# A change to a kernel

A Trainium2 kernel in raw Bass. Each change is traced through the code before it is run; then its result is given, and at the end why.

## The inputs

From the reference program:

~~~python
kernel_name = 'mk_conv_seq_d2_conv_nchw128_r2_482877'
~~~

The reference program's inputs, by name, type and shape:

~~~text
x: float32 [8, 64, 64, 64]
L0_conv_k_td: float32 [9, 64, 64]
L0_conv_k_dt: float32 [9, 64, 64]
L0_conv_k_lr: float32 [9, 64, 64]
L0_conv_k_rl: float32 [9, 64, 64]
L1_conv_gn1_w: float32 [64]
L1_conv_gn1_b: float32 [64]
L1_conv_w_qkv: float32 [384, 64]
L1_conv_w_out: float32 [64, 128]
L1_conv_gn2_w: float32 [64]
L1_conv_gn2_b: float32 [64]
~~~

## The kernel

This version passes the check below. Parts that the changes do not touch are left out, as marked.

~~~python
import numpy as np
import concourse.bass as bass
from concourse import mybir
from contextlib import ExitStack
F32 = mybir.dt.float32
F16 = mybir.dt.float16
ALU = mybir.AluOpType
ACT = mybir.ActivationFunctionType
B, C, H, W = 8, 64, 64, 64
KW = 9
P = 2 * C
J = W // 2
HALO = 2
TAPS = 2 * HALO + 1
ROW = B * J
STEPS = H - 1
GROUPS = 2
GB = B // GROUPS
SLOTS = 3
LOW_SCALE = 256.0
PROJ_SCALE = 2.0
BODY = 9
LONG_BODY = 21
RAW_ROWS = 7
RAW_SLOTS = 3
RAW_FIRST = 2
RAW_B = RAW_ROWS * W + 2
assert H == W and STEPS % BODY == 0 and LONG_BODY == RAW_ROWS * RAW_SLOTS and STEPS % LONG_BODY == 0
HEADS, DH = 4, 32
assert HEADS * DH == P
NW = W * J
CHUNK = 512
NCHUNK = NW // CHUNK
UNITS = 2 * NCHUNK
KBANKS = NW // 2 // P
EPS_GN, EPS_ATTN = 1e-5, 1e-6
SUBS = 4
SUB = CHUNK // SUBS
HALVES = slice(0, J // 2), slice(J // 2, J)
BLOCKS = STEPS // BODY
FIRST, REST = slice(0, 2), slice(2, B)
TAP_ORDER = (HALO, 0, 1, 3, 4)
def columns(d):
    off = d - HALO
    return slice(max(0, -off), J - max(0, off)), slice(max(0, off), J + min(0, off))
def constants():
    p = np.arange(P)
    head = p // DH
    group = (p % C) // 2
    row = np.arange(SUBS * DH)
    places = SUBS * head[:, None] + (row // DH)[None, :] == (row % DH)[None, :]
    sub, to = np.divmod(np.arange(SUBS * P), P)
    back = (p % DH)[:, None] == (SUBS * head[to] + sub)[None, :]
    return np.concatenate([np.eye(P), head[:, None] == head[None, :], (group[:, None] == group[None, :]) / 4.0,
                           places, back], axis=1).astype(np.float32)
def build(nc, x, k_td, k_dt, k_lr, k_rl, gn1_w, gn1_b, w_qkv, w_out, gn2_w, gn2_b, consts, out):
    with ExitStack() as ctx:
        def sb(name, shape, dt=F32):
            return ctx.enter_context(nc.sbuf_tensor(name, shape, dt))
        def sem(name):
            return ctx.enter_context(nc.semaphore(name))
# ... lines 62 to 69 left out
        rows_h = sb("rows_h", [P, H, B, J])
        cols_w = sb("cols_w", [P, W * B * J])
        bank = [ctx.enter_context(nc.psum_tensor(f"bank{n}", [P, 512], F32)) for n in range(8)]
        conv = ((bank[0], bank[4], bank[6]), (bank[1], bank[5], bank[7]))
        key_ps, tok_ps, acc_ps, query_ps, small_ps, out_ps = bank[0:2], bank[2], bank[3], bank[4:6], bank[6], bank[7]
# ... lines 75 to 81 left out
        qp = flat_h[:, 0:2 * UNITS * CHUNK].rearrange("p (r u n) -> p r u n", r=2, u=UNITS)
        recip_b = flat_h[:, 2 * UNITS * CHUNK:3 * UNITS * CHUNK].rearrange("p (u n) -> p u n", u=UNITS)
        proj = flat_h[:, 3 * UNITS * CHUNK:3 * UNITS * CHUNK + 2 * NW].rearrange("p (r n) -> p r n", r=2)
# ... lines 85 to 87 left out
        kp = sb("kp", [P, 4, 512])
        ex = sb("ex", [P, 4, 512])
        fin = sb("fin", [P, J, W])
        fin_tail = recip_b.rearrange("p u n -> p (u n)").rearrange("p (c j w) -> p c j w", c=2, j=J)
        back_to_heads = scan_rows[:, 0:SUBS * P].rearrange("p (s n) -> p s n", s=SUBS)
        back_ps = (key_ps[0], key_ps[1], query_ps[0], query_ps[1], acc_ps, key_ps[0], key_ps[1], query_ps[0])
        last_den_ps = (small_ps, acc_ps)
        last_ps = (out_ps, tok_ps, query_ps[1], acc_ps)
        cst = sb("cst", [P, 3 * P + SUBS * DH])
        ident, same_head, group_mean, head_of = (cst[:, 0:P], cst[:, P:2 * P], cst[:, 2 * P:3 * P],
                                                 cst[:, 3 * P:3 * P + SUBS * DH])
        ones = sb("ones", [P, DH])
        row_of_ones = sb("row_of_ones", [P, 512], F16)
# ... lines 101 to 123 left out
        den_w = sb("den_w", [P, SUBS * DH])
        kv = sb("kv", [P, P])
        mix = sb("mix", [P, C])
# ... lines 127 to 158 left out
        yn_ready, tok_done, tok_ready = sem("yn_ready"), sem("tok_done"), sem("tok_ready")
        key_done, key_exp, kp_ready, acc_used = sem("key_done"), sem("key_exp"), sem("kp_ready"), sem("acc_used")
        query_done, query_exp, qp_ready = sem("query_done"), sem("query_exp"), sem("qp_ready")
        acc_read, small_done, small_read = sem("acc_read"), sem("small_done"), sem("small_read")
        recip_ready, normed, norm2 = sem("recip_ready"), sem("normed"), sem("norm2")
        bounced = sem("bounced")
        passed = sem("passed")
        var_ready, scale_ready = sem("var_ready"), sem("scale_ready")
        recip_sent = [sem(f"recip_sent{m}") for m in range(2)]
        normed_last, back_loaded, back_done = sem("normed_last"), sem("back_loaded"), sem("back_done")
        tail_done, tail_read = sem("tail_done"), sem("tail_read")
        last_stated = sem("last_stated")
        last_out, last_read, last_sum, last_affine = (sem("last_out"), sem("last_read"), sem("last_sum"),
                                                      sem("last_affine"))
        last_ready = [sem(f"last_ready{h}") for h in range(2)]
        proj_done, proj_read = sem("proj_done"), sem("proj_read")
        affine_ready, affine_done, fin_ready = sem("affine_ready"), sem("affine_done"), sem("fin_ready")
        def at_least(eng, s, n):
            if not isinstance(n, int) or n > 0:
                eng.wait_ge(s, n)
        def settled(eng):
            eng.sem_inc(passed, 1)
        def load_weights(eng, s, k):
            for pi, po, tap, pair in ((0, 0, 0, 0), (1, 1, 0, 0), (1, 0, 1, 0), (0, 1, 1, 1)):
                n = TAPS - tap
                eng.dma_start(wts[pi * C:(pi + 1) * C, s, pair:pair + n, po * C:(po + 1) * C],
                              k[tap:KW:2, :, :].rearrange("t i o -> i t o")).then_inc(wts_loaded[s], 16)
        def split_weights(eng, k):
            eng.wait_ge(wts_loaded[k], 64)
            eng.wait_ge(blanked, 1)
            eng.tensor_copy(w_high[:, k], wts[:, k]).then_inc(w_high_ready[k], 1)
            eng.wait_ge(w_high_ready[k], 1)
            eng.tensor_tensor(wts[:, k], wts[:, k], w_high[:, k], ALU.subtract).then_inc(w_high_ready[k], 1)
            eng.wait_ge(w_high_ready[k], 2)
            eng.tensor_scalar(w_low[:, k], wts[:, k], LOW_SCALE, None, ALU.mult).then_inc(w_low_ready[k], 1)
        def small_step(b, n):
            if isinstance(b, int):
                return n + 1 if b == 1 else 6 * b - 8 + (n - 3 if b == B + 1 else n + 1)
            return b * 6 + (n - 7)
        def chunk_of(i):
            return slice(i * CHUNK, (i + 1) * CHUNK)
        def has_next(b, cur):
            return cur and not (isinstance(b, int) and b == B - 1)
        def low_of(eng, b, par):
            at_least(eng, high_part, b + 1)
            eng.tensor_tensor(split[:, par, 1], yn[:, par], split[:, par, 0], ALU.subtract).then_inc(low_part, 1)
        def batches(eng, body):
            for b in (0, 1):
                body(b, b % 2, True, b >= 1, False)
            with eng.Fori(0, (B - 4) // 2) as n:
                for i in range(2):
                    body(n * 2 + (2 + i), i, True, True, True)
            for b in (B - 2, B - 1):
                body(b, b % 2, True, True, True)
        def one_head(m, h):
            src = bounce[m, SUBS * h:SUBS * (h + 1), :]
            return bass.AP(tensor=src.tensor, offset=src.offset, ap=[[0, DH], [DH * SUB, UNITS // 2], [1, CHUNK]])
        bounce = nc.dram_tensor("bounce", (2, P, SUB), F32).ap()
        block = ctx.enter_context(nc.Block())
        @block.sync
        def _(sp):
            sp.dma_start(row0[0:C, :, 1:1 + W], x[:, :, 0, :].rearrange("b c w -> c b w")).then_inc(row0_loaded, 16)
            sp.dma_start(row0[C:P, :, 0:W], x[:, :, 0, :].rearrange("b c w -> c b w")).then_inc(row0_loaded, 16)
            def load_raw(n, first, last, loaded):
                s, h0 = n % RAW_SLOTS, 1 + n * RAW_ROWS
                for half in range(2):
                    at = 1 - half
                    sp.dma_start(raw[half * C:(half + 1) * C, s, :, at + first * W:at + last * W],
                                 x[:, :, h0 + first:h0 + last, :].rearrange("b c h w -> c b (h w)")).then_inc(loaded, 16)
# ... lines 228 to 243 left out
            for n, v in enumerate((gn1_w, gn1_b, gn2_w, gn2_b)):
                for d in range(2):
                    sp.dma_start(norm[d * C:(d + 1) * C, n:n + 1], v.rearrange("(c a) -> c a", a=1))\
                      .then_inc(norm_loaded, 16)
            def broadcast(c, m):
                at_least(sp, recip_ready, 2 * c + m + 1)
                settled(sp)
                at_least(sp, recip_sent[m], 64 * c)
                settled(sp)
                sp.dma_start(bounce[m], recip[:, m, :]).then_inc(bounced, 16)
                at_least(sp, bounced, 16 * (2 * c + m + 1))
                settled(sp)
                at_least(sp, normed, UNITS * c)
                for h in range(HEADS):
                    sp.dma_start(recip_b[h * DH:(h + 1) * DH, 4 * m:4 * m + 4, :], one_head(m, h))\
                      .then_inc(recip_sent[m], 16)
            def store(c, rows, fin=fin, sides=(0, 1)):
                for d in sides:
                    dst = out[bass.ds(c, 1), :, :, :] if not isinstance(c, int) else out[c:c + 1]
                    dst = dst.rearrange("o c (j d) w -> d (o c) j w", d=2)[d]
                    sp.dma_start(dst[:, rows, :], fin[d * C:(d + 1) * C, rows, :]).then_inc(stored, 16)
# ... lines 265 to 267 left out
            sp.dma_start(back_to_heads, consts[:, 3 * P + SUBS * DH:].rearrange("p (s n) -> p s n", s=SUBS))\
              .then_inc(back_loaded, 16)
            with sp.Fori(0, (B - 4) // 2) as n:
                for i in range(2):
                    c = n * 2 + (2 + i)
                    for m in range(2):
                        broadcast(c, m)
                    at_least(sp, fin_ready, n * 2 + (i + 2))
                    settled(sp)
                    store(n * 2 + i, slice(0, J))
            for m in range(2):
                broadcast(B - 2, m)
            sp.wait_ge(fin_ready, B - 2)
            store(B - 4, slice(0, J))
            sp.wait_ge(fin_ready, B - 1)
            store(B - 3, slice(0, J))
            for h, rows in enumerate(HALVES):
                sp.wait_ge(fin_ready, B + h)
# ... lines 286 to 291 left out
        def _(pool):
# ... lines 293 to 295 left out
            nc.gpsimd.memset(row_of_ones[:], 1.0)
            nc.gpsimd.memset(first_rows[:], 0.0).then_inc(cleared, 1)
            pool.wait_ge(cleared, 1)
            for d in range(2):
                nc.gpsimd.memset(first_rows[d * C:d * C + 1, :], 1.0).then_inc(cleared, 1)
            pool.wait_ge(cleared, 3)
            nc.gpsimd.memset(minus_one[:], -1.0)
            nc.gpsimd.memset(part[:], 1.0 / DH)
            nc.gpsimd.memset(half[:], -0.5).then_inc(zeroed, 1)
            for k in range(1, 4):
                split_weights(pool, k)
            def scale_of(images, var, ready):
                pool.wait_ge(var, 1)
                nc.gpsimd.tensor_tensor(scale1[:, images], dev[:, images], half[:, images], ALU.pow).then_inc(ready, 1)
                pool.wait_ge(ready, 1)
                nc.gpsimd.tensor_scalar(scale1[:, images], scale1[:, images], norm[:, 0:1], 1.0 / PROJ_SCALE, ALU.mult,
                                        ALU.mult).then_inc(ready, 1)
            scale_of(FIRST, var_ready, scale_ready)
            scale_of(REST, rest_var_ready, rest_scale_ready)
            def normalise_units(b, par, m):
                at_least(pool, recip_sent[m], 64 * b)
                for u in range(4 * m, 4 * m + 4):
                    nc.gpsimd.tensor_tensor(qp[:, 1 - par, u, :], qp[:, 1 - par, u, :], recip_b[:, u, :],
                                            ALU.mult).then_inc(normed, 1)
            def scale_of_output(b, par):
                nc.gpsimd.tensor_tensor(scale2[:, par:par + 1], dev2[:, 1:2], half[:, 0:1], ALU.pow)\
                    .then_inc(scale_ready, 1)
                at_least(pool, scale_ready, 2 * b - 1)
                settled(pool)
                nc.gpsimd.tensor_scalar(scale2[:, par:par + 1], scale2[:, par:par + 1], norm[:, 2:3], None,
                                        ALU.mult).then_inc(scale_ready, 1)
            def scale_and_shift(b, par):
                scale_of_output(b, par)
                at_least(pool, scale_ready, 2 * b)
                settled(pool)
                nc.gpsimd.tensor_scalar(shift2[:, par:par + 1], dev2[:, 3:4], scale2[:, par:par + 1],
                                        norm[:, 3:4], ALU.mult, ALU.add).then_inc(affine_ready, 1)
            def iteration(b, par, cur, prev, pp):
                if prev:
                    normalise_units(b, par, 0)
                if pp:
                    at_least(pool, small_read, small_step(b, 5))
                    scale_and_shift(b, par)
                if prev:
                    normalise_units(b, par, 1)
                if pp:
                    at_least(pool, affine_done, b - 1)
                    at_least(pool, stored, b * 32 - 63)
                    nc.gpsimd.tensor_tensor(
                        fin[:, :, :].rearrange("p j w -> p w j"),
# ... lines 346 to 349 left out
            def residual(q):
                pool.wait_ge(affine_done, B - 1 + q // 2)
                rows = slice(q * J // 4, (q + 1) * J // 4)
                last = nc.gpsimd.tensor_tensor(
                    fin_tail[:, 0, rows, :].rearrange("p j w -> p w j"),
                    proj[:, 0, :].rearrange("p (w j) -> p w j", j=J)[:, :, rows], cols[:, :, B - 2, rows], ALU.add)
                if q % 2:
                    last.then_inc(fin_ready, 1)
            pool.wait_ge(tail_read, 6)
            scale_and_shift(B, 0)
            residual(0)
            pool.wait_ge(tail_read, 8)
            scale_of_output(B + 1, 1)
            for q in (1, 2, 3):
                residual(q)
        @block.tensor
        def _(pe):
# ... lines 367 to 389 left out
            for n in range(3):
                nc.tensor.transpose(tok_ps[:, n * P:(n + 1) * P], wl[:, n].rearrange("p d c -> p (d c)"), ident)
            nc.tensor.transpose(acc_ps[:, 0:C], wol[:, :], cst[0:C, 0:C]).then_inc(wt_done, 1)
            def image_mean(n, images, to, ready, done):
                pe.wait_ge(ready, n + 1)
                nc.tensor.matmul(to[:, n * B + images.start:n * B + images.stop], group_mean,
                                 (agg[:, images, 0], spread[:, images])[n], start=True, stop=True).then_inc(done, 1)
            for n in range(2):
                image_mean(n, FIRST, small_ps, stat_ready, stat_done)
# ... lines 399 to 426 left out
            def queries(b, par, i):
                at_least(pe, qp_ready, UNITS * b + 2 * i)
                for d in range(2):
                    nc.tensor.matmul(query_ps[d][:, :], first_rows[rows_of[d], :], row_of_ones[rows_of[d], :],
                                     start=True, stop=False)
                for k, w in ((0, w_two_high), (0, w_two_low), (1, w_two_high)):
                    for d in range(2):
                        last = nc.tensor.matmul(query_ps[d][:, :], w[rows_of[d], 0],
                                                split[rows_of[d], par, k, i * CHUNK:(i + 1) * CHUNK],
                                                start=False, stop=k == 1)
                        if k == 1:
                            last.then_inc(query_done, 1)
            def gather(b, i):
                at_least(pe, kp_ready, KBANKS * b + 2 * i + 2)
                at_least(pe, tok_ready, 4 * b + i + 1)
                if i == 0:
                    at_least(pe, acc_read, b)
                for n in range(4):
                    for d in range(2):
                        nc.tensor.matmul(acc_ps[d * C:(d + 1) * C, 0:P], tok[:, i % 2, n * P + d * C:n * P + (d + 1) * C],
                                         kp[:, (2 * i + d) % 4, n * P:(n + 1) * P],
                                         start=i == 0 and n == 0, stop=i == 3 and n == 3, skip_group_check=True)
                for n in range(4):
                    last = nc.tensor.matmul(acc_ps[DH * n:DH * (n + 1), P:3 * P], ones[:, :],
                                            kp[:, (2 * i + n // 2) % 4, (n % 2) * 2 * P:(n % 2 + 1) * 2 * P],
                                            start=False, stop=i == 3, skip_group_check=True)
                last.then_inc(acc_used, 1)
            def sums(to):
                for d in range(2):
                    nc.tensor.matmul(to[:, 0:P], acc_s[:, d * P:(d + 1) * P], part[:, :],
                                     start=d == 0, stop=d == 1)
                return nc.tensor.matmul(to[:, P:2 * P], w_v[:, :], acc_g[:, :], start=True, stop=True)
            def group_sums(v):
                return nc.tensor.matmul(small_ps[:, 0:1], group_mean, v, start=True, stop=True)
# ... lines 461 to 473 left out
            def denominators(b, par, m):
                at_least(pe, small_read, small_step(b, 2 * m + 1) - 1)
                at_least(pe, qp_ready, UNITS * (b - 1) + 4 * m + 4)
                for s in range(SUBS):
                    for u in range(4):
                        last = nc.tensor.matmul(small_ps[DH * u:DH * (u + 1), 0:SUB], den_w[:, s * DH:(s + 1) * DH],
                                                qp[:, 1 - par, 4 * m + u, s * SUB:(s + 1) * SUB],
                                                start=s == 0, stop=s == SUBS - 1)
                last.then_inc(small_done, 1)
            def output(c, cpar, i):
                at_least(pe, proj_read, NCHUNK * c + (0, 0, 1, 3)[i])
                at_least(pe, normed, UNITS * c + 2 * i + 2)
                for d in range(2):
                    last = nc.tensor.matmul(proj_ps[i][d * C:(d + 1) * C, :], mix[:, :],
                                            qp[:, cpar, 2 * i + d, :], start=True, stop=True)
                last.then_inc(proj_done, 1)
            def iteration(b, par, cur, prev, pp):
                for i in range(4):
# ... lines 492 to 517 left out
                        at_least(pe, small_read, small_step(b, 2))
                        if not pp:
                            pe.wait_ge(rest_shift_ready, 1)
                        output(b - 1, 1 - par, 0)
                    if cur and i == 3:
                        gather(b, 3)
                    if i == 3 and prev:
                        at_least(pe, small_read, small_step(b, 5 if pp else 3))
                        output(b - 1, 1 - par, 1)
            batches(pe, iteration)
            def last_denominators(m):
                for s in range(SUBS):
                    for u in range(4):
                        last = nc.tensor.matmul(last_den_ps[m][DH * u:DH * (u + 1), 0:SUB],
                                                den_w[:, s * DH:(s + 1) * DH],
                                                qp[:, 1, 4 * m + u, s * SUB:(s + 1) * SUB],
                                                start=s == 0, stop=s == SUBS - 1)
                last.then_inc(tail_done, 1)
            def reciprocals_back(m):
                pe.wait_ge(recip_ready, 2 * (B - 1) + m + 1)
                for s in range(SUBS):
                    for u in range(4):
                        here = slice(DH * u, DH * (u + 1))
                        last = nc.tensor.matmul(back_ps[4 * m + u][:, s * SUB:(s + 1) * SUB], back_to_heads[here, s, :],
                                                recip[here, m, :], start=True, stop=True)
                last.then_inc(back_done, 1)
            def one_before_last(i):
                pe.wait_ge(normed, UNITS * (B - 2) + 2 * i + 2)
                for d in range(2):
                    last = nc.tensor.matmul((out_ps, tok_ps)[i - 2][d * C:(d + 1) * C, :], mix[:, :], qp[:, 0, 2 * i + d, :],
                                            start=True, stop=True)
                last.then_inc(proj_done, 1)
            def last_output(i):
                pe.wait_ge(normed_last, 2 * i + 2)
                for d in range(2):
                    last = nc.tensor.matmul(last_ps[i][d * C:(d + 1) * C, :], mix_last[:, :], qp[:, 1, 2 * i + d, :],
                                            start=True, stop=True)
                last.then_inc(last_out, 1)
            pe.wait_ge(acc_read, B)
            pe.wait_ge(kp_ready, KBANKS * B)
            sums(key_ps[0]).then_inc(tail_done, 1)
            pe.wait_ge(tail_read, 1)
            pe.wait_ge(qp_ready, UNITS * B)
            pe.wait_ge(small_read, small_step(B - 1, 5))
            pe.wait_ge(proj_read, NCHUNK * (B - 2) + 2)
            for m in range(2):
                last_denominators(m)
            pe.wait_ge(tail_read, 2)
            nc.tensor.matmul(small_ps[:, 0:C], kv[:, :], w_o[:, :], start=True, stop=True).then_inc(tail_done, 1)
            pe.wait_ge(back_loaded, 16)
            reciprocals_back(0)
            one_before_last(2)
            pe.wait_ge(tok_ready, 4 * B)
            one_before_last(3)
            pe.wait_ge(normed_last, 3)
            pe.wait_ge(tail_read, 3)
            reciprocals_back(1)
            pe.wait_ge(tail_read, 4)
            pe.wait_ge(proj_read, NCHUNK * (B - 2) + 3)
            last_output(0)
            pe.wait_ge(stat_ready, 2 * B - 1)
            group_sums(agg2[:, 0:1]).then_inc(tail_done, 1)
            pe.wait_ge(proj_read, NCHUNK * (B - 1))
            last_output(1)
            last_output(2)
            pe.wait_ge(stat_ready, 2 * B)
            pe.wait_ge(tail_read, 5)
            group_sums(dev2[:, 2:3]).then_inc(tail_done, 1)
            last_output(3)
            pe.wait_ge(stat_ready, 2 * B + 1)
            pe.wait_ge(tail_read, 6)
            group_sums(agg2[:, 0:1]).then_inc(tail_done, 1)
            pe.wait_ge(stat_ready, 2 * B + 2)
            pe.wait_ge(tail_read, 7)
            group_sums(dev2[:, 2:3]).then_inc(tail_done, 1)
        @block.vector
        def _(dve):
            def row_low_part(slot, g, rows):
                gb = slice(g * GB, (g + 1) * GB)
                dve.wait_ge(row_ready[g], rows)
                nc.vector.tensor_tensor(low[:, slot, gb, :], state[:, slot, gb, :],
                                        high[:, slot, gb, :], ALU.subtract).then_inc(low_ready[g], 1)
            def start(g, rows, src):
                gb = slice(g * GB, (g + 1) * GB)
                nc.vector.tensor_copy(high[:, 0, gb, :], src).then_inc(high_ready[g], 1)
                nc.vector.tensor_copy(state[:, 0, gb, :], src).then_inc(row_ready[g], 1)
                row_low_part(0, g, rows)
            def step(u, g, rows, add, beside):
                slot = (u + 1) % SLOTS
                gb = slice(g * GB, (g + 1) * GB)
                for to, ready in ((high[:, slot, gb, :], high_ready), (state[:, slot, gb, :], row_ready)):
                    nc.vector.scalar_tensor_tensor(
                        out=to, in0=conv[g][u % SLOTS][:, 0:GB * J].rearrange("p (b j) -> p b j", b=GB), scalar=0.0, in1=add,
                        op0=ALU.max, op1=ALU.add).then_inc(ready[g], 1)
                beside(g)
                row_low_part(slot, g, rows)
# ... lines 614 to 656 left out
                        def stat(b, g):
                            first, count = ((0, BODY // 2), (BODY // 2, BODY - BODY // 2))[g]
                            nc.vector.bn_stats(stats[:, b, bass.ds(n * 2 + (g - 2), 1), :].rearrange("p o s -> p (o s)"),
                                               cols[:, bass.ds(n * -BODY + (W + first), count), b, :])
                        steps(n, stat)
            def link(ins, count):
                ins.then_inc(chain, 1)
                dve.wait_ge(chain, count)
            def last_stats(b):
                return nc.vector.bn_stats(stats[:, b, 2 * BLOCKS - 2, :], cols[:, 0:W - (BLOCKS - 1) * BODY, b, :])
            def aggregate(b):
                return nc.vector.bn_aggr(agg[:, b, :], stats[:, b, :, :].rearrange("p n s -> p (n s)"))
            def spread_of(images, ps, at):
                link(nc.vector.scalar_tensor_tensor(out=dev[:, images], in0=ps[:, images], scalar=-1.0,
                                                    in1=agg[:, images, 0], op0=ALU.mult, op1=ALU.add), at)
                link(nc.vector.tensor_tensor(dev[:, images], dev[:, images], dev[:, images], ALU.mult), at + 1)
                return nc.vector.tensor_tensor(spread[:, images], dev[:, images], agg[:, images, 1], ALU.add)
            def variance_of(images, ps):
                return nc.vector.tensor_scalar(dev[:, images], ps[:, B + images.start:B + images.stop], EPS_GN, None, ALU.add)
            def shift_of(images, ps, at):
                link(nc.vector.scalar_tensor_tensor(out=shift1[:, images], in0=ps[:, images], scalar=-1.0,
                                                    in1=scale1[:, images], op0=ALU.mult, op1=ALU.mult), at)
                return nc.vector.tensor_scalar(shift1[:, images], shift1[:, images], bias1[:, :], None, ALU.add)
# ... lines 680 to 700 left out
            def normalise(b, par):
                at_least(dve, query_done, UNITS * (b - 1))
                one = lambda v: v[:, bass.ds(b, 1)]
                nc.vector.tensor_scalar(yn[:, par, :].rearrange("p (w j) -> p w j", j=J),
                                        cols[:, :, bass.ds(b, 1), :].rearrange("p w o j -> p w (o j)"),
                                        one(scale1), one(shift1), ALU.mult, ALU.add).then_inc(yn_ready, 1)
            def keys(b, i):
                for m in (2 * i, 2 * i + 1):
                    at_least(dve, key_exp, KBANKS * b + m + 1)
                    at_least(dve, acc_used, 4 * b + m // 2 - 1)
                    nc.vector.scalar_tensor_tensor(out=kp[:, m % 4, :], in0=ex[:, m % 2, :], scalar=1.0,
                                                   in1=key_ps[m % 2][:, :], op0=ALU.min, op1=ALU.max)\
                        .then_inc(kp_ready, 1)
            def queries(b, par, i):
                for u in (2 * i, 2 * i + 1):
                    at_least(dve, query_exp, UNITS * b + u + 1)
                    at_least(dve, proj_done, NCHUNK * (b - 2) + i + 1)
                    nc.vector.scalar_tensor_tensor(out=qp[:, par, u, :], in0=ex[:, 2 + u % 2, :], scalar=1.0,
                                                   in1=query_ps[u % 2][:, :], op0=ALU.min, op1=ALU.max)\
                        .then_inc(qp_ready, 1)
            def small(b, n):
# ... lines 722 to 739 left out
                if n in (1, 3):
# ... lines 741 to 744 left out
                    at_least(dve, bounced, 16 * (2 * (b - 2) + m + 1))
                    nc.vector.reciprocal(recip[:, m, :], den[:, :]).then_inc(recip_ready, 1)
            def aggregate_output(stated, n):
                at_least(dve, stated, n)
                settled(dve)
                nc.vector.bn_aggr(agg2[:, :], stats2[:, :, :].rearrange("p n s -> p (n s)")).then_inc(stat_ready, 1)
            def output_stats(b, par):
                at_least(dve, proj_read, NCHUNK * (b - 1))
                for i in range(NCHUNK):
                    last = nc.vector.bn_stats(stats2[:, i, :], proj[:, par, i * CHUNK:(i + 1) * CHUNK])
                last.then_inc(norm2, 1)
                aggregate_output(norm2, b - 1)
            def rest_of_stats(i):
                if i == 1:
                    for b in range(5, B):
                        last = last_stats(b)
                    link(last, 5)
                if i > 1:
                    for b in ((2, 3, 4), (5, 6, 7))[i - 2]:
                        last = aggregate(b)
                    if i == 3:
                        last.then_inc(rest_stat_ready, 1)
            def iteration(b, par, cur, prev, pp):
                for i in range(4):
                    if i == 3 and pp:
# ... lines 770 to 772 left out
                    if i == 0 and prev and not pp:
                        dve.wait_ge(rest_stat_ready, 1)
                        dve.wait_ge(rest_stat_done, 1)
                        spread_of(REST, out_ps, 6).then_inc(rest_stat_ready, 1)
                    if i < 2 and prev:
                        small(b, 2 * i)
# ... lines 779 to 782 left out
                    if i == 0 and prev and not pp:
                        dve.wait_ge(rest_stat_done, 2)
                        variance_of(REST, out_ps).then_inc(rest_var_ready, 1)
                    if i < 2 and prev:
                        small(b, 2 * i + 1)
# ... lines 788 to 791 left out
                    if i == 1 and prev and not pp:
                        dve.wait_ge(rest_scale_ready, 2)
                        shift_of(REST, out_ps, 8).then_inc(rest_shift_ready, 1)
                        dve.wait_ge(rest_shift_ready, 1)
                    if i == (1 if prev and not pp else 0) and has_next(b, cur):
# ... lines 797 to 799 left out
            def deviation(step):
                dve.wait_ge(tail_done, step)
                nc.vector.tensor_scalar(dev2[:, 3:4], small_ps[:, 0:1], -1.0, None, ALU.mult)
                nc.vector.scalar_tensor_tensor(out=dev2[:, 0:1], in0=small_ps[:, 0:1], scalar=-1.0, in1=agg2[:, 0:1],
                                               op0=ALU.mult, op1=ALU.add).then_inc(tail_read, 1)
                dve.wait_ge(tail_read, step)
                nc.vector.tensor_scalar(dev2[:, 2:3], dev2[:, 0:1], dev2[:, 0:1], agg2[:, 1:2],
                                        ALU.mult, ALU.add).then_inc(stat_ready, 1)
            def variance(step):
                dve.wait_ge(tail_done, step)
                nc.vector.tensor_scalar(dev2[:, 1:2], small_ps[:, 0:1], EPS_GN, None, ALU.add).then_inc(tail_read, 1)
            def stats_before_last(i):
                dve.wait_ge(proj_read, NCHUNK * (B - 2) + i + 1)
                return nc.vector.bn_stats(stats2[:, i, :], proj[:, 0, chunk_of(i)])
            def last_reciprocal(m):
                dve.wait_ge(tail_done, 2 + m)
                sum_ = (den, acc_g)[m]
                nc.vector.tensor_scalar(sum_[:, :], last_den_ps[m][:, 0:SUB], EPS_ATTN, None, ALU.add)\
                    .then_inc(tail_read, 1)
                dve.wait_ge(tail_read, 2 + m)
                dve.wait_ge(bounced, 16 * (2 * (B - 2) + m + 1))
                nc.vector.reciprocal(recip[:, m, :], sum_[:, :]).then_inc(recip_ready, 1)
            def last_normalised(u):
                dve.wait_ge(back_done, u // 4 + 1)
                nc.vector.tensor_tensor(qp[:, 1, u, :], qp[:, 1, u, :], back_ps[u][:, :], ALU.mult).then_inc(normed_last, 1)
            def tail():
                dve.wait_ge(tail_done, 1)
                nc.vector.tensor_tensor(den_w[:, :], key_ps[0][:, 0:P], head_of, ALU.mult)
                nc.vector.tensor_tensor(kv[:, :], key_ps[0][:, P:2 * P], same_head, ALU.mult).then_inc(tail_read, 1)
                stats_before_last(0)
                stats_before_last(1)
                for m in range(2):
                    last_reciprocal(m)
                dve.wait_ge(tail_done, 4)
                nc.vector.tensor_copy(mix_last[:, :], small_ps[:, 0:C]).then_inc(tail_read, 1)
                for u in (0, 1):
                    last_normalised(u)
                stats_before_last(2)
                for u in (2, 3):
                    last_normalised(u)
                stats_before_last(3).then_inc(norm2, 1)
                aggregate_output(norm2, B - 1)
                for u in (4, 5):
                    last_normalised(u)
                dve.wait_ge(affine_ready, B - 1)
                deviation(5)
                for u in (6, 7):
                    last_normalised(u)
                variance(6)
                for i in range(NCHUNK):
                    dve.wait_ge(last_out, i + 1)
                    nc.vector.bn_stats(stats2[:, i, :], last_ps[i][:, :]).then_inc(last_stated, 1)
                aggregate_output(last_stated, NCHUNK)
                dve.wait_ge(affine_ready, B)
                deviation(7)
                variance(8)
                first, second = HALVES
                mine = lambda rows: proj[:, 1, :].rearrange("p (w j) -> p w j", j=J)[:, :, rows]
                dve.wait_ge(last_read, NCHUNK)
                dve.wait_ge(scale_ready, 2 * (B + 1))
                nc.vector.tensor_scalar(shift2[:, 1:2], dev2[:, 3:4], scale2[:, 1:2], norm[:, 3:4], ALU.mult, ALU.add)\
                    .then_inc(affine_ready, 1)
                nc.vector.scalar_tensor_tensor(out=fin_tail[:, 1, first, :].rearrange("p j w -> p w j"), in0=mine(first),
                                               scalar=scale2[:, 1:2], in1=cols[:, :, B - 1, first], op0=ALU.mult,
                                               op1=ALU.add).then_inc(last_sum, 1)
                dve.wait_ge(last_affine, 1)
                nc.vector.tensor_tensor(fin_tail[:, 1, second, :].rearrange("p j w -> p w j"), mine(second),
                                        cols[:, :, B - 1, second], ALU.add).then_inc(last_ready[1], 1)
            for i in range(NCHUNK):
# ... lines 869 to 878 left out
                nc.vector.tensor_tensor(split[:, 0, 1, n], yn[:, 0, n], split[:, 0, 0, n],
                                        ALU.subtract).then_inc(low_part if i == NCHUNK - 1 else first_low, 1)
            batches(dve, iteration)
            tail()
        @block.scalar
        def _(act):
            load_weights(act, 0, k_td)
            def down(slot, n, between=lambda: None):
                for g in range(GROUPS):
                    gb = slice(g * GB, (g + 1) * GB)
                    act.wait_ge(high_ready[g], n)
                    act.activation(high_down[:, slot, gb, :], high[:, slot, gb, :], ACT.Copy,
                                   scale=1.0 / LOW_SCALE).then_inc(down_ready[g], 1)
                    if g == 0:
                        between()
                for g in range(GROUPS):
                    act.wait_ge(row_ready[g], n)
            def save(slot, to):
                act.activation(to, state[:, slot, :, :], ACT.Copy).then_inc(saved, 1)
            def scatter(pw, u, n=0):
                ph, jh = u % 2, n * -3 + (H // 2 - 1 - (u + 1) // 2)
                dst = cols_w[ph * C:(ph + 1) * C, :].rearrange("p (w two b j) -> p w two b j", two=2, b=B, j=J)
                dst = dst[:, :, pw, :, bass.ds(jh, 1)].rearrange("p w b o -> p (o b) w")
                s = act.activation(dst, state[pw * C:(pw + 1) * C, (u + 1) % SLOTS, :, :], ACT.Copy)
                if pw == 1:
                    s.then_inc(saved, 1)
# ... lines 905 to 931 left out
            act.activation(ident_16[:, :], ident, ACT.Copy)
            act.activation(w_o[:, :], acc_ps[:, 0:C], ACT.Copy).then_inc(wt_ready, 1)
            def high_of_cols(b, par, n, ready):
                w = slice(n.start // J, n.stop // J)
                act.activation(split[:, par, 0, n].rearrange("p (w j) -> p w j", j=J), cols[:, w, b, :], ACT.Identity,
                               bias=shift1[:, b:b + 1], scale=scale1[:, b:b + 1]).then_inc(ready, 1)
            def high_of(b, par):
                at_least(act, yn_ready, b + NCHUNK)
                act.activation(split[:, par, 0], yn[:, par], ACT.Copy).then_inc(high_part, 1)
            def tokens(b, i):
                at_least(act, tok_done, 4 * b + i + 1)
                at_least(act, acc_used, 4 * b + i - 1)
                act.activation(tok[:, i % 2, :], tok_ps[:, :], ACT.Copy).then_inc(tok_ready, 1)
            def gathered(b):
                at_least(act, acc_used, 4 * b)
                at_least(act, small_read, small_step(b, 0) - 1)
                act.activation(acc_g[:, :], acc_ps[:, 0:P], ACT.Copy)
                act.activation(acc_s[:, :], acc_ps[:, P:3 * P], ACT.Copy).then_inc(acc_read, 1)
            def collect(c, cpar, chunks):
                for i in chunks:
                    at_least(act, proj_done, NCHUNK * c + i + 1)
                    if i == 0:
                        at_least(act, fin_ready, c)
                    act.activation(proj[:, cpar, i * CHUNK:(i + 1) * CHUNK], proj_ps[i][:, :], ACT.Copy)\
                       .then_inc(proj_read, 1)
            def iteration(b, par, cur, prev, pp):
                for i in range(4):
                    if i == 0 and prev:
# ... lines 960 to 981 left out
                if pp and not (isinstance(b, int) and b == B - 1):
                    affine(b, par, slice(0, J))
            def affine(b, par, rows):
                at_least(act, affine_ready, b)
                part_o = proj[:, par, :].rearrange("p (w j) -> p w j", j=J)[:, :, rows]
                act.activation(part_o, part_o, ACT.Identity, bias=shift2[:, par:par + 1],
                               scale=scale2[:, par:par + 1]).then_inc(affine_done, 1)
            def tail():
                gathered(B)
                collect(B - 2, 0, (1,))
                affine(B - 1, 1, slice(0, J))
                for i in (2, 3):
                    act.wait_ge(proj_done, NCHUNK * (B - 2) + i + 1)
                    act.activation(proj[:, 0, chunk_of(i)], (out_ps, tok_ps)[i - 2][:, :], ACT.Copy).then_inc(proj_read, 1)
                act.wait_ge(fin_ready, B - 1)
                for i in range(NCHUNK):
                    act.wait_ge(last_stated, i + 1)
                    act.activation(proj[:, 1, chunk_of(i)], last_ps[i][:, :], ACT.Copy).then_inc(last_read, 1)
                    if i == 1:
                        for rows in HALVES:
                            affine(B, 0, rows)
                first, second = HALVES
                act.wait_ge(affine_ready, B + 1)
                act.wait_ge(last_read, NCHUNK)
                part_o = proj[:, 1, :].rearrange("p (w j) -> p w j", j=J)[:, :, second]
                act.activation(part_o, part_o, ACT.Identity, bias=shift2[:, 1:2], scale=scale2[:, 1:2])\
                   .then_inc(last_affine, 1)
                act.wait_ge(last_sum, 1)
                act.activation(fin_tail[:, 1, first, :], fin_tail[:, 1, first, :], ACT.Identity, bias=shift2[:, 1:2],
                               scale=1.0).then_inc(last_ready[0], 1)
                for h, rows in enumerate(HALVES):
                    act.wait_ge(last_ready[h], 1)
                    dst = out[B - 1:B].rearrange("o c (j d) w -> d (o c) j w", d=2)[1]
                    act.dma_start(dst[:, rows, :], fin_tail[C:P, 1, rows, :]).then_inc(stored, 16)
# ... lines 1016 to 1020 left out
_INS = ["x", "L0_conv_k_td", "L0_conv_k_dt", "L0_conv_k_lr", "L0_conv_k_rl", "L1_conv_gn1_w", "L1_conv_gn1_b",
        "L1_conv_w_qkv", "L1_conv_w_out", "L1_conv_gn2_w", "L1_conv_gn2_b"]
def kernel(**inputs):
    import concourse.bacc as bacc
    from concourse.bass_utils import run_bass_kernel_spmd
    nc = bacc.Bacc("TRN2", target_bir_lowering=False, num_devices=1)
    arrays = {name: np.ascontiguousarray(inputs[name]) for name in _INS}
    arrays["consts"] = constants()
    args = [nc.dram_tensor(name, a.shape, mybir.dt.from_np(a.dtype), kind="ExternalInput").ap()
            for name, a in arrays.items()]
    args.append(nc.dram_tensor("out", (B, C, H, W), F32, kind="ExternalOutput").ap())
    build(nc, *args)
    r = run_bass_kernel_spmd(nc, [arrays], core_ids=[0])
    return r.results[0]["out"]
~~~

## The check

Each version is built for the chip and then run in the instruction-level simulator with its race detector on. The run must end, and the outputs must be finite and agree with the reference within bounds. A version can fail by a data race, a semaphore race, a deadlock, NaN or inf, wrong values, a read of memory that it has not written, or a refusal by the build. The simulator fills memory that was never written with NaN and refuses most reads of bytes that still belong to an earlier tile.

## Change 1, to the kernel above

~~~diff
--- before.py
+++ after.py
@@ -36,6 +36,7 @@
 EPS_GN, EPS_ATTN = 1e-5, 1e-6
 SUBS = 4
 SUB = CHUNK // SUBS
+LAST_ORDER = (0, 1, 3, 2)
 HALVES = slice(0, J // 2), slice(J // 2, J)
 BLOCKS = STEPS // BODY
 FIRST, REST = slice(0, 2), slice(2, B)
@@ -91,6 +92,7 @@
         fin_tail = recip_b.rearrange("p u n -> p (u n)").rearrange("p (c j w) -> p c j w", c=2, j=J)
         back_to_heads = scan_rows[:, 0:SUBS * P].rearrange("p (s n) -> p s n", s=SUBS)
         back_ps = (key_ps[0], key_ps[1], query_ps[0], query_ps[1], acc_ps, key_ps[0], key_ps[1], query_ps[0])
+        back_before_ps = (key_ps[0], key_ps[1], tok_ps, query_ps[0])
         last_den_ps = (small_ps, acc_ps)
         last_ps = (out_ps, tok_ps, query_ps[1], acc_ps)
         cst = sb("cst", [P, 3 * P + SUBS * DH])
@@ -170,6 +172,7 @@
         last_stated = sem("last_stated")
         last_out, last_read, last_sum, last_affine = (sem("last_out"), sem("last_read"), sem("last_sum"),
                                                       sem("last_affine"))
+        normed_before, back_copied, normed_late = sem("normed_before"), sem("back_copied"), sem("normed_late")
         last_ready = [sem(f"last_ready{h}") for h in range(2)]
         proj_done, proj_read = sem("proj_done"), sem("proj_read")
         affine_ready, affine_done, fin_ready = sem("affine_ready"), sem("affine_done"), sem("fin_ready")
@@ -275,8 +278,7 @@
                     at_least(sp, fin_ready, n * 2 + (i + 2))
                     settled(sp)
                     store(n * 2 + i, slice(0, J))
-            for m in range(2):
-                broadcast(B - 2, m)
+            broadcast(B - 2, 0)
             sp.wait_ge(fin_ready, B - 2)
             store(B - 4, slice(0, J))
             sp.wait_ge(fin_ready, B - 1)
@@ -336,7 +338,7 @@
                 if pp:
                     at_least(pool, small_read, small_step(b, 5))
                     scale_and_shift(b, par)
-                if prev:
+                if prev and has_next(b, cur):
                     normalise_units(b, par, 1)
                 if pp:
                     at_least(pool, affine_done, b - 1)
@@ -355,6 +357,10 @@
                     proj[:, 0, :].rearrange("p (w j) -> p w j", j=J)[:, :, rows], cols[:, :, B - 2, rows], ALU.add)
                 if q % 2:
                     last.then_inc(fin_ready, 1)
+            for u in (6, 7):
+                pool.wait_ge(back_copied, u - 5)
+                nc.gpsimd.tensor_tensor(qp[:, 1, u, :], qp[:, 1, u, :], recip_b[:, u, :], ALU.mult)\
+                    .then_inc(normed_late, 1)
             pool.wait_ge(tail_read, 6)
             scale_and_shift(B, 0)
             residual(0)
@@ -521,7 +527,7 @@
                         output(b - 1, 1 - par, 0)
                     if cur and i == 3:
                         gather(b, 3)
-                    if i == 3 and prev:
+                    if i == 3 and prev and has_next(b, cur):
                         at_least(pe, small_read, small_step(b, 5 if pp else 3))
                         output(b - 1, 1 - par, 1)
             batches(pe, iteration)
@@ -533,57 +539,64 @@
                                                 qp[:, 1, 4 * m + u, s * SUB:(s + 1) * SUB],
                                                 start=s == 0, stop=s == SUBS - 1)
                 last.then_inc(tail_done, 1)
-            def reciprocals_back(m):
-                pe.wait_ge(recip_ready, 2 * (B - 1) + m + 1)
+            def reciprocals_back(c, m, to):
+                pe.wait_ge(recip_ready, 2 * c + m + 1)
                 for s in range(SUBS):
                     for u in range(4):
                         here = slice(DH * u, DH * (u + 1))
-                        last = nc.tensor.matmul(back_ps[4 * m + u][:, s * SUB:(s + 1) * SUB], back_to_heads[here, s, :],
+                        last = nc.tensor.matmul(to[u][:, s * SUB:(s + 1) * SUB], back_to_heads[here, s, :],
                                                 recip[here, m, :], start=True, stop=True)
                 last.then_inc(back_done, 1)
             def one_before_last(i):
-                pe.wait_ge(normed, UNITS * (B - 2) + 2 * i + 2)
                 for d in range(2):
-                    last = nc.tensor.matmul((out_ps, tok_ps)[i - 2][d * C:(d + 1) * C, :], mix[:, :], qp[:, 0, 2 * i + d, :],
-                                            start=True, stop=True)
+                    last = nc.tensor.matmul((small_ps, out_ps, tok_ps)[i - 1][d * C:(d + 1) * C, :], mix[:, :],
+                                            qp[:, 0, 2 * i + d, :], start=True, stop=True)
                 last.then_inc(proj_done, 1)
             def last_output(i):
-                pe.wait_ge(normed_last, 2 * i + 2)
                 for d in range(2):
                     last = nc.tensor.matmul(last_ps[i][d * C:(d + 1) * C, :], mix_last[:, :], qp[:, 1, 2 * i + d, :],
                                             start=True, stop=True)
                 last.then_inc(last_out, 1)
+            pe.wait_ge(back_loaded, 16)
+            pe.wait_ge(kp_ready, KBANKS * B)
+            pe.wait_ge(tok_ready, 4 * B)
+            pe.wait_ge(qp_ready, UNITS * B - 1)
+            reciprocals_back(B - 2, 1, back_before_ps)
             pe.wait_ge(acc_read, B)
-            pe.wait_ge(kp_ready, KBANKS * B)
-            sums(key_ps[0]).then_inc(tail_done, 1)
+            pe.wait_ge(qp_ready, UNITS * B)
+            sums(query_ps[1]).then_inc(tail_done, 1)
+            pe.wait_ge(small_read, small_step(B - 1, 5))
+            one_before_last(1)
             pe.wait_ge(tail_read, 1)
-            pe.wait_ge(qp_ready, UNITS * B)
-            pe.wait_ge(small_read, small_step(B - 1, 5))
             pe.wait_ge(proj_read, NCHUNK * (B - 2) + 2)
-            for m in range(2):
-                last_denominators(m)
+            last_denominators(0)
+            pe.wait_ge(normed_before, 2)
+            one_before_last(2)
+            last_denominators(1)
             pe.wait_ge(tail_read, 2)
             nc.tensor.matmul(small_ps[:, 0:C], kv[:, :], w_o[:, :], start=True, stop=True).then_inc(tail_done, 1)
-            pe.wait_ge(back_loaded, 16)
-            reciprocals_back(0)
-            one_before_last(2)
-            pe.wait_ge(tok_ready, 4 * B)
+            pe.wait_ge(normed_before, 4)
             one_before_last(3)
+            reciprocals_back(B - 1, 0, back_ps[0:4])
             pe.wait_ge(normed_last, 3)
             pe.wait_ge(tail_read, 3)
-            reciprocals_back(1)
+            reciprocals_back(B - 1, 1, back_ps[4:8])
             pe.wait_ge(tail_read, 4)
             pe.wait_ge(proj_read, NCHUNK * (B - 2) + 3)
             last_output(0)
             pe.wait_ge(stat_ready, 2 * B - 1)
             group_sums(agg2[:, 0:1]).then_inc(tail_done, 1)
             pe.wait_ge(proj_read, NCHUNK * (B - 1))
+            pe.wait_ge(normed_last, 4)
             last_output(1)
-            last_output(2)
+            pe.wait_ge(normed_last, 5)
+            pe.wait_ge(normed_late, 2)
+            last_output(3)
             pe.wait_ge(stat_ready, 2 * B)
             pe.wait_ge(tail_read, 5)
             group_sums(dev2[:, 2:3]).then_inc(tail_done, 1)
-            last_output(3)
+            pe.wait_ge(normed_last, 6)
+            last_output(2)
             pe.wait_ge(stat_ready, 2 * B + 1)
             pe.wait_ge(tail_read, 6)
             group_sums(agg2[:, 0:1]).then_inc(tail_done, 1)
@@ -808,6 +821,10 @@
             def variance(step):
                 dve.wait_ge(tail_done, step)
                 nc.vector.tensor_scalar(dev2[:, 1:2], small_ps[:, 0:1], EPS_GN, None, ALU.add).then_inc(tail_read, 1)
+            def normalised_before_last(u):
+                dve.wait_ge(back_done, 1)
+                nc.vector.tensor_tensor(qp[:, 0, u, :], qp[:, 0, u, :], back_before_ps[u - 4][:, :], ALU.mult)\
+                    .then_inc(normed_before, 1)
             def stats_before_last(i):
                 dve.wait_ge(proj_read, NCHUNK * (B - 2) + i + 1)
                 return nc.vector.bn_stats(stats2[:, i, :], proj[:, 0, chunk_of(i)])
@@ -817,37 +834,40 @@
                 nc.vector.tensor_scalar(sum_[:, :], last_den_ps[m][:, 0:SUB], EPS_ATTN, None, ALU.add)\
                     .then_inc(tail_read, 1)
                 dve.wait_ge(tail_read, 2 + m)
-                dve.wait_ge(bounced, 16 * (2 * (B - 2) + m + 1))
+                if m == 0:
+                    dve.wait_ge(bounced, 16 * (2 * (B - 2) + 1))
                 nc.vector.reciprocal(recip[:, m, :], sum_[:, :]).then_inc(recip_ready, 1)
             def last_normalised(u):
-                dve.wait_ge(back_done, u // 4 + 1)
+                dve.wait_ge(back_done, u // 4 + 2)
                 nc.vector.tensor_tensor(qp[:, 1, u, :], qp[:, 1, u, :], back_ps[u][:, :], ALU.mult).then_inc(normed_last, 1)
             def tail():
+                stats_before_last(0)
+                for u in (4, 5):
+                    normalised_before_last(u)
                 dve.wait_ge(tail_done, 1)
-                nc.vector.tensor_tensor(den_w[:, :], key_ps[0][:, 0:P], head_of, ALU.mult)
-                nc.vector.tensor_tensor(kv[:, :], key_ps[0][:, P:2 * P], same_head, ALU.mult).then_inc(tail_read, 1)
-                stats_before_last(0)
+                nc.vector.tensor_tensor(den_w[:, :], query_ps[1][:, 0:P], head_of, ALU.mult)
+                nc.vector.tensor_tensor(kv[:, :], query_ps[1][:, P:2 * P], same_head, ALU.mult).then_inc(tail_read, 1)
+                for u in (6, 7):
+                    normalised_before_last(u)
+                last_reciprocal(0)
                 stats_before_last(1)
-                for m in range(2):
-                    last_reciprocal(m)
+                last_reciprocal(1)
                 dve.wait_ge(tail_done, 4)
                 nc.vector.tensor_copy(mix_last[:, :], small_ps[:, 0:C]).then_inc(tail_read, 1)
                 for u in (0, 1):
                     last_normalised(u)
                 stats_before_last(2)
-                for u in (2, 3):
-                    last_normalised(u)
+                last_normalised(2)
                 stats_before_last(3).then_inc(norm2, 1)
                 aggregate_output(norm2, B - 1)
-                for u in (4, 5):
+                for u in (3, 4):
                     last_normalised(u)
                 dve.wait_ge(affine_ready, B - 1)
                 deviation(5)
-                for u in (6, 7):
-                    last_normalised(u)
+                last_normalised(5)
                 variance(6)
-                for i in range(NCHUNK):
-                    dve.wait_ge(last_out, i + 1)
+                for n, i in enumerate(LAST_ORDER):
+                    dve.wait_ge(last_out, n + 1)
                     nc.vector.bn_stats(stats2[:, i, :], last_ps[i][:, :]).then_inc(last_stated, 1)
                 aggregate_output(last_stated, NCHUNK)
                 dve.wait_ge(affine_ready, B)
@@ -988,16 +1008,20 @@
                                scale=scale2[:, par:par + 1]).then_inc(affine_done, 1)
             def tail():
                 gathered(B)
-                collect(B - 2, 0, (1,))
-                affine(B - 1, 1, slice(0, J))
-                for i in (2, 3):
+                for i in (1, 2, 3):
                     act.wait_ge(proj_done, NCHUNK * (B - 2) + i + 1)
-                    act.activation(proj[:, 0, chunk_of(i)], (out_ps, tok_ps)[i - 2][:, :], ACT.Copy).then_inc(proj_read, 1)
+                    act.activation(proj[:, 0, chunk_of(i)], (small_ps, out_ps, tok_ps)[i - 1][:, :], ACT.Copy)\
+                       .then_inc(proj_read, 1)
+                    if i == 1:
+                        affine(B - 1, 1, slice(0, J))
+                act.wait_ge(back_done, 3)
+                for u in (6, 7):
+                    act.activation(recip_b[:, u, :], back_ps[u][:, :], ACT.Copy).then_inc(back_copied, 1)
                 act.wait_ge(fin_ready, B - 1)
-                for i in range(NCHUNK):
-                    act.wait_ge(last_stated, i + 1)
+                for n, i in enumerate(LAST_ORDER):
+                    act.wait_ge(last_stated, n + 1)
                     act.activation(proj[:, 1, chunk_of(i)], last_ps[i][:, :], ACT.Copy).then_inc(last_read, 1)
-                    if i == 1:
+                    if n == 1:
                         for rows in HALVES:
                             affine(B, 0, rows)
                 first, second = HALVES
~~~

### Trace

1. Diff in order.
- `LAST_ORDER = (0, 1, 3, 2)` is added.
- `back_before_ps` names banks 0, 1, 2, 4.
- Three semaphores are added: `normed_before`, `back_copied`, `normed_late`.
- SP: `broadcast(B - 2, 1)` is dropped.
- Pool: `normalise_units(b, par, 1)` is skipped at b=7. Units 6 and 7 of the last image are multiplied by `recip_b`.
- PE iteration: `output(6, ., 1)` is skipped at b=7.
- PE tail: `reciprocals_back` takes c, m, banks. `one_before_last` gains i=1 into `small_ps` and loses its `normed` wait. `last_output` loses its wait. `sums` moves to `query_ps[1]`. Waits are rearranged.
- DVE tail: `normalised_before_last` for units 4..7, a new order, and a conditional `bounced` wait.
- ACT tail: copies i=1..3, copies banks into `recip_b` for units 6 and 7, and uses the new order.

2. Constants: NW=2048, CHUNK=512, NCHUNK=4, UNITS=8, KBANKS=8, SUB=128. Banks: key 0/1, tok 2, acc 3, query 4/5, small 6, out 7. `has_next` is false only for a Python int b=7 (or no `cur`), so inside the Fori both guards stay true.

3. Broadcast counts. For m=0, images 0..6 give `recip_sent[0]` = 448, and `normalise_units(7, par, 0)` waits 64*7=448. For m=1 the counter stops at 384, and the only wait for 448 was the skipped call. `bounced` reaches 13*16=208; `last_reciprocal(0)` waits 16*13=208. For m=1, the earlier SP read of `recip[:, 1]` was for image 5, and the DVE line in `small` waits on it before writing image 6. The reader of image 6's value is now PE, and `last_denominators(1)`, later on PE, leads to `tail_done` 3. Matmuls complete in program order, so DVE's overwrite is ordered.

4. First reciprocal return. `reciprocals_back(6, 1, ...)` waits `recip_ready` 14, `back_loaded` 16, `kp_ready` 64, `tok_ready` 32 and `qp_ready` 63. Banks 0, 1, 2, 4 have then been read for the last time; query bank 4 carried unit 6, increment 63. `sums(query_ps[1])` waits `qp_ready` 64 and `acc_read` 8. DVE reads bank 5 under `tail_done` 1. This closes.

5. Units of image 6 feeding the output. `normed` counts 8 per b=1..6, 48 in total, then four more at b=7: unit 0 gives 49, unit 1 gives 50, unit 2 gives 51, unit 3 gives 52. `output(6, ., 0)` waits `UNITS * c + 2 * i + 2` = 50, covering units 0 and 1. Units 4..7 are multiplied by DVE: `normed_before` 2 precedes `one_before_last(2)`, and 4 precedes `one_before_last(3)`. Both are covered.

6. `one_before_last(1)` reads `qp[:, 0, 2 * i + d, :]`, units 2 and 3. Pool writes them with `qp[:, 1 - par, u, :]` at b=7, par=1, so the same bytes. The old path was `output(6, ., 1)` with `at_least(pe, normed, 52)`. That call is gone, and the removed line in `one_before_last` would also have waited 48+4=52. Does another PE wait imply 52?
- `recip_ready` 14, `kp_ready` and `qp_ready` 64 are DVE increments. DVE's `queries` waits on `query_exp` and `proj_done` 24, not on Pool's b=7 work.
- `tok_ready` 32 and `acc_read` 8 are ACT increments, from `tokens(7, 3)` and `gathered(8)`; their printed waits are `tok_done`, `acc_used` and `small_read`.
- `small_read` at `small_step(7, 5)` = 42-8+6 = 40 is DVE reading group sums. Pool waits for this same value after the four multiplies, just before `scale_and_shift`, so the edge runs into Pool, not out.
- `back_loaded` is SP's constant load.

7. Could ACT carry the edge through `fin_ready`? `collect(6, ...)` at i=0 waits `fin_ready` 6. SP stores image 5 after `fin_ready` 7, and the two halves of image 6 after 8 and 9, so value 7 belongs to Pool's b=7 and value 6 to b=6. The b=6 work precedes units 2 and 3 of image 6. Pool's b=7 sum also needs `affine_done` 6, which ACT supplies by `affine(7, ...)`, now placed after the copy of chunk 1, itself the result of `one_before_last(1)`. `fin_ready` 7 therefore cannot precede this matmul.

8. Could hidden iteration lines carry it? Part of PE, DVE and ACT `iteration` and part of `small` are left out. The values Pool publishes after unit 3 at b=7 are `scale_ready`, `affine_ready` and `fin_ready`, beside the `passed` increments of `settled`. The first two follow `small_read` 40. A wait on `normed` above 50 in an unseen line is not shown; the verdict does not guess one. On the printed lines PE can read units 2 and 3 after only `normed` 50. The Trainium skill page "Trainium Architecture — The Big Picture" states that engines run in parallel and are ordered only by semaphores. This is an open write-read pair on SBUF.

9. Remaining banks. `one_before_last(1)` writes bank 6 after `small_read` 40. ACT copies it before `proj_read` 26, which `last_denominators(0)` awaits. `one_before_last(2)` writes bank 7 after 26, so chunk 0 was read. `one_before_last(3)` writes bank 2 after DVE's unit 6 read, `normed_before` 4. Final `reciprocals_back(7, 0)` uses banks 0, 1, 4, 5, whose DVE reads ended by `normed_before` 4 and `tail_read` 1. `reciprocals_back(7, 1)` uses 3, 0, 1, 4 after `normed_last` 3 and `tail_read` 3. `last_output(3)` writes bank 3 after unit 4, `normed_last` 5. `last_output(2)` writes bank 5 after `normed_last` 6; unit 3 was read at 4. All close.

10. Late units. ACT, not Pool, reads PSUM banks 1 and 4 into `recip_b` units 6 and 7; Pool multiplies from SBUF only, which is legal. Each Pool multiply waits `back_copied` 1 or 2. `normed_late` 2 precedes `last_output(3)`. `fin_tail[:, 1]` covers units 4..7 and is written by DVE only after `last_read` 4, downstream of that output. No overlap remains.

11. Progress. Tail counts run `tail_done` 1 sums, 2 and 3 denominators, 4 mix, 5..8 statistics; `tail_read` 1 kv, 2 and 3 reciprocals, 4 mix. PE's `normed_before` 2 needs `back_done` 1 and, through `stats_before_last(0)`, `proj_read` 25. DVE's `back_done` 2 and 3 are `u // 4 + 2`. ACT's affine(7) needs Pool's b=7, which needs nothing from the tail before it. Pool's late multiplies need `back_done` 3, reached before PE waits on `normed_late`. `LAST_ORDER` matches the PE output order 0, 1, 3, 2 and ACT follows it. No cycle shows.

12. Forecast. The single finding is the lost `normed` 52 between Pool's multiply of `qp[:, 0, 2:4]` and PE's `one_before_last(1)`. The missing order is independent of schedule; stale finite values would occur only if PE actually arrived early. The race detector should meet the pair first. The doubt left is an unseen line that orders it.

Verdict before the run: it fails with a data race (chance of passing: 12 in 100).

### Result

The version failed with a data race.

~~~text
RaceCondition: Single-core race (core 0)
READ(rows_h) without proper synchronization with prior op WRITE(rows_h) which is Pool instruction #97, but this READ is only synchronized with Pool instructions through #96.
Prior Instruction I-478 :  PL TensorTensor out=[dt.float32@rows_h_set+1024:[[16384, 128], [1, 512]]] in=[dt.float32@rows_h_set+1024:[[16384, 128], [1, 512]], dt.float32@rows_h_set+9216:[[16384, 128], [1, 512]]] op=AluOpType.mult  update:S[normed]++1
Current Instruction I-3843 :  PE Matmult wait:S[small_read]>=40 out=[dt.float32@bank6_set:[[512, 64], [1, 512]]] in=[dt.float32@rows_h_set+1024:[[16384, 128], [1, 512]], dt.float32@mix_set:[[64, 128], [1, 64]]] start_tensor_calc=True stop_tensor_calc=True tile_size=(128, 64) tile_position=(0, 0) 
~~~

## Trying a fix

Step 6 already found it: Pool #97 writes `rows_h` column 1024, which is `qp[:, 0, 2, :]`, and PE I-3843 reads it into bank6 in `one_before_last(1)` behind `small_read` 40 only. A repair can supply `normed` 52, covering units 2 and 3.

~~~diff
--- before.py
+++ after.py
@@ -567,4 +567,5 @@
             sums(query_ps[1]).then_inc(tail_done, 1)
             pe.wait_ge(small_read, small_step(B - 1, 5))
+            pe.wait_ge(normed, UNITS * (B - 2) + 4)
             one_before_last(1)
             pe.wait_ge(tail_read, 1)
~~~

Images 0 to 5 give `normed` 48 and units 0 to 3 of image 6 bring it to 52, its final value, so the wait covers both operands. Those four multiplies need `recip_sent[0]` 448, which `broadcast(B - 2, 0)` supplies without the PE tail, so no cycle should arise. Units 4 to 7 keep their `normed_before` waits. The remaining risk is a second fault, hidden so far, in the rearranged tail or in left-out lines. Chance of passing: 88 in 100.

The patched version passed the check.

The run confirms that waiting for `normed` 52 clears the race and that no other fault shows in the simulator; the patched version was not run on a chip. The patch cures the fault and gives up no part of the change, only an overlap that was never safe. One wait covers units 2 and 3. The cause's "behind `small_read` 40 only" is too narrow: PE had also passed `normed` 50, which covers units 0 and 1.

## Why change 1 failed

The deciding rule, that engines are ordered only through semaphores, is in the Trainium skill's architecture page. Before the change `output(b - 1, 1 - par, 1)` at b=7 waited for 48+2+2 = 52 and protected these reads. `small_read` 40 is a value that Pool waits for and does not raise. By that page a chip is exposed as well: PE could read unnormalised queries. That was not run.

The trace in hindsight. Steps 5 and 6 decided it: 50 waited for, 52 needed, and `small_read` 40 pointing the wrong way. Step 7 closed the route through `fin_ready`. Step 8 rested on left-out iteration lines; the message settles that none of them ordered the pair. The patched version's pass, with only the 52 wait added, shows that the check found no fault in the bank reuse of step 9, the late units of step 10 or the progress argument of step 11.

To carry over. When a consumer is moved from a loop's last trip into a tail and its wait is dropped, recompute the semaphore value its operands need. Then confirm that some wait still on that engine reaches it, or reaches a value of another semaphore that gives the same order; such a value counts only if it is raised after the producer's write, by the producer or by an engine that has waited for that write.
